# A change to a kernel

A Trainium2 kernel in Tile. Each change is traced through the code before it is run; then its result is given, and at the end why.

## The inputs

From the reference program:

~~~python
kernel_name = 'mk_xattn_seq_d4_seqx_r4_b829f0'
~~~

The reference program's inputs, by name, type and shape:

~~~text
x: float32 [8, 100, 512]
ctx_2048: float32 [8, 361, 512]
mask_Bx1xSxS2_ff0: float32 [8, 1, 100, 361]
L0_xattn_Wq: float32 [512, 512]
L0_xattn_bq: float32 [512]
L0_xattn_Wk: float32 [512, 128]
L0_xattn_bk: float32 [128]
L0_xattn_Wv: float32 [512, 128]
L0_xattn_bv: float32 [128]
L0_xattn_Wo: float32 [512, 512]
L0_xattn_bo: float32 [512]
L0_xattn_gamma: float32 [512]
L0_xattn_beta: float32 [512]
L1_xattn_ln1_w: float32 [512]
L1_xattn_ln1_b: float32 [512]
L1_xattn_ln2_w: float32 [512]
L1_xattn_ln2_b: float32 [512]
L1_xattn_maa_x: float32 [512]
L1_xattn_maa_w: float32 [512]
L1_xattn_maa_k: float32 [512]
L1_xattn_maa_v: float32 [512]
L1_xattn_maa_r: float32 [512]
L1_xattn_maa_g: float32 [512]
L1_xattn_maa_w1: float32 [512, 160]
L1_xattn_maa_w2: float32 [5, 32, 512]
L1_xattn_time_decay: float32 [512]
L1_xattn_decay_w1: float32 [512, 64]
L1_xattn_decay_w2: float32 [64, 512]
L1_xattn_faaaa: float32 [32, 16, 1]
L1_xattn_Wr: float32 [512, 512]
L1_xattn_Wk: float32 [512, 512]
L1_xattn_Wv: float32 [512, 512]
L1_xattn_Wg: float32 [512, 512]
L1_xattn_Wo: float32 [512, 512]
L1_xattn_gn_w: float32 [512]
L1_xattn_gn_b: float32 [512]
L1_xattn_fmaa_k: float32 [512]
L1_xattn_fmaa_r: float32 [512]
L1_xattn_fWk: float32 [512, 512]
L1_xattn_fWr: float32 [512, 512]
L1_xattn_fWv: float32 [512, 512]
L2_xattn_w_q: float32 [512, 512]
L2_xattn_w_k: float32 [512, 512]
L2_xattn_w_v: float32 [512, 512]
L2_xattn_w_o: float32 [512, 512]
L2_xattn_alpha: float32 []
L3_xattn_ln1_scale: float32 [512]
L3_xattn_ln1_offset: float32 [512]
L3_xattn_wq1: float32 [512, 2048]
L3_xattn_bq1: float32 [2048]
L3_xattn_wk1: float32 [512, 2048]
L3_xattn_bk1: float32 [2048]
L3_xattn_wv1: float32 [512, 2048]
L3_xattn_bv1: float32 [2048]
L3_xattn_wo1: float32 [2048, 512]
L3_xattn_bo1: float32 [512]
L3_xattn_bias_k1: float32 [1, 1, 16, 128]
L3_xattn_bias_v1: float32 [1, 1, 16, 128]
L3_xattn_ln2_scale: float32 [512]
L3_xattn_ln2_offset: float32 [512]
L3_xattn_wq2: float32 [512, 2048]
L3_xattn_bq2: float32 [2048]
L3_xattn_wk2: float32 [512, 2048]
L3_xattn_bk2: float32 [2048]
L3_xattn_wv2: float32 [512, 2048]
L3_xattn_bv2: float32 [2048]
L3_xattn_wo2: float32 [2048, 512]
L3_xattn_bo2: float32 [512]
L3_xattn_bias_k2: float32 [1, 1, 16, 128]
L3_xattn_bias_v2: float32 [1, 1, 16, 128]
L3_xattn_ln_mlp_scale: float32 [512]
L3_xattn_ln_mlp_offset: float32 [512]
L3_xattn_w_fc1: float32 [512, 2048]
L3_xattn_b_fc1: float32 [2048]
L3_xattn_w_fc2: float32 [2048, 512]
L3_xattn_b_fc2: float32 [512]
~~~

## The kernel

This version passes the check below. Parts that the changes do not touch are left out, as marked.

~~~python
from contextlib import ExitStack
import numpy as np
import concourse.bass as bass
import concourse.tile as tile
from concourse import mybir
from concourse._compat import with_exitstack
from concourse.masks import make_identity
F32 = mybir.dt.float32
AF = mybir.ActivationFunctionType
ALU = mybir.AluOpType
AX = mybir.AxisListType
PSUM = bass.MemoryType.PSUM
P = 128
B, L, C, S = 8, 100, 512, 361
T = B * L
NC = C // P
HB = B // 2
HT = HB * L
BLK = ((0, 128), (128, 128), (256, S - 256))
KB = 121
FLT_MAX = 3.4028234663852886e38
PV = [
# ... lines 23 to 33 left out
PV_AT, PV_N = {}, 0
# ... lines 35 to 37 left out
RV = [
# ... lines 39 to 41 left out
RV_AT, RV_N = {}, 0
# ... lines 43 to 46 left out
def kernel_body(ctx: ExitStack, tc: tile.TileContext, d: dict, out: bass.AP):
    nc = tc.nc
    const = ctx.enter_context(tc.tile_pool(name="const", bufs=1))
    xpool = ctx.enter_context(tc.tile_pool(name="xres", bufs=1))
    ident = const.tile([P, P], F32, tag="ident", name="ident")
    make_identity(nc, ident)
    pv = const.tile([P, PV_N], F32, tag="pv", name="pv")
    nc.sync.dma_start(out=pv, in_=d["pvec"])
    eps6 = const.tile([P, 1], F32, tag="eps6", name="eps6")
    nc.vector.memset(eps6, 1e-6)
    eps5 = const.tile([P, 1], F32, tag="eps5", name="eps5")
    nc.vector.memset(eps5, 1e-5)
    alpha = const.tile([P, 1], F32, tag="alpha", name="alpha")
    mv = const.tile([L, B, 2], F32, tag="mv", name="mv")
    rstd = const.tile([L, B], F32, tag="rstd", name="rstd")
    def col(name, c):
        at = PV_AT[name] + c
        return pv[:, at : at + 1]
    def row_bcast(dst, name, parts, lo=0, n=None):
        at, size = RV_AT[name]
        n = size if n is None else n
        nc.sync.dma_start(out=dst, in_=d["rvec"][0:1, at + lo : at + lo + n].to_broadcast([parts, n]))
    row_bcast(alpha, "L2_xattn_alpha", P)
    x = [xpool.tile([L, C], F32, tag=f"x{b}", name=f"x{b}") for b in range(B)]
    def load(pool, name, k, n, tag, lo=None):
        t = pool.tile([P, k, n], F32, tag=tag, name=tag)
        src = d[name] if lo is None else d[name][:, lo : lo + n]
        nc.sync.dma_start(out=t, in_=src.rearrange("(c p) n -> p c n", p=P))
        return t
    def mm_sum(dst, pairs):
        for i, (lt, r) in enumerate(pairs):
            nc.tensor.matmul(dst, lhsT=lt, rhs=r, start=(i == 0), stop=(i == len(pairs) - 1))
    def stats(pool, b, into=None):
        st = pool.tile([L, 6], F32, tag="bnst", name="bnst")
        nc.vector.bn_stats(st, x[b])
        nc.vector.bn_aggr((mv if into is None else into)[:, b, :], st)
    def finish_stats(eps):
        nc.scalar.activation(rstd, mv[:, :, 1], AF.Sqrt, bias=eps[:L], scale=1.0)
        nc.vector.reciprocal(rstd, rstd)
    def normalized(dst, b):
        nc.vector.tensor_scalar(
            dst, x[b], mv[:, b, 0:1], rstd[:, b : b + 1], ALU.subtract, ALU.mult
        )
    def to_channels(dst, rows, psum, tag, scale=None, offset=None):
        for h in range(2):
            tiles = [rows(b) for b in range(h * HB, (h + 1) * HB)]
            for c in range(NC):
                pt = psum.tile([P, 512], F32, tag=tag, name="pt")
                for i, t in enumerate(tiles):
                    nc.tensor.transpose(pt[:, i * L : (i + 1) * L], t[:, c * P : (c + 1) * P], ident[:L, :L])
                o = dst[:, c, h * HT : (h + 1) * HT]
                if scale is None:
                    nc.scalar.copy(o, pt[:, :HT])
                else:
                    nc.scalar.activation(o, pt[:, :HT], AF.Identity, scale=col(scale, c), bias=col(offset, c))
    def layer_norm_half(dst, h, pool, psum, tag, scale, offset, bufs=2):
# ... lines 103 to 108 left out
        for i, b in enumerate(bs):
            t = pool.tile([L, C], F32, tag="xhat", name="xhat", bufs=bufs)
            normalized(t, b)
            pt = psum.tile([P, 512], F32, tag=tag, name="pt")
# ... lines 113 to 119 left out
    def layer_norm_channels(dst, pool, psum, tag, scale, offset):
        for b in range(B):
            stats(pool, b)
        finish_stats(eps5)
        def rows(b):
            t = pool.tile([L, C], F32, tag="xhat", name="xhat", bufs=4)
            normalized(t, b)
            return t
        to_channels(dst, rows, psum, tag, scale, offset)
    def transpose_probs(psum, pool, pr, n2):
        pt = psum.tile([P, 512], F32, tag="tp", name="pt")
        for k, n in enumerate((128, 128, n2)):
            nc.tensor.transpose(pt[:n, k * L : (k + 1) * L], pr[:, k * 128 : k * 128 + n], ident[:L, :L])
        at = pool.tile([P, 3, L], F32, tag="probT", name="probT")
        nc.vector.tensor_copy(at[:, 0:2, :].rearrange("p k l -> p (k l)"), pt[:, : 2 * L])
        nc.scalar.copy(at[:n2, 2, :], pt[:n2, 2 * L : 3 * L])
        return at
    NH = 16
    prep = ctx.enter_context(tc.tile_pool(name="prep", bufs=1))
    def prepare(layer, tmp):
        wx = prep.tile([P, NC, NH], F32, tag=f"wx{layer}", name="wx")
        for h in range(NH):
            wq = tmp.tile([P, NC, P], F32, tag="wqx", name="wqx")
            nc.sync.dma_start(out=wq, in_=d[f"L3_xattn_wq{layer}"][h])
            kb = tmp.tile([P, 2, P], F32, tag="kb", name="kb")
# ... lines 145 to 151 left out
        hv = tmp.tile([NH, 3, P], F32, tag="hv", name="hv")
# ... lines 153 to 155 left out
        ch = prep.tile([NH, 1], F32, tag=f"ch{layer}", name="ch")
        nc.vector.tensor_reduce(ch, hv[:, 0], AX.X, ALU.add)
        dv = prep.tile([P, NH], F32, tag=f"dv{layer}", name="dv")
        at, bt = PV_AT[f"L3_xattn_bias_v{layer}"], PV_AT[f"L3_xattn_bv{layer}"]
# ... lines 160 to 163 left out
    folded = ctx.enter_context(tc.tile_pool(name="folded", bufs=1, space=bass.MemoryType.DRAM))
    carry = wctx.enter_context(tc.tile_pool(name="carry", bufs=1))
    mv1 = const.tile([L, B, 2], F32, tag="mv1", name="mv1")
    rstd1 = const.tile([L, B], F32, tag="rstd1", name="rstd1")
    groups = ((0, 1, 2, 3), (4, 5, 6), (7,))
    wpool = wctx.enter_context(tc.tile_pool(name="w", bufs=4))
    with ExitStack() as es:
        p1 = es.enter_context(tc.tile_pool(name="l0_1", bufs=1))
        p2 = es.enter_context(tc.tile_pool(name="l0_2", bufs=2))
        p4 = es.enter_context(tc.tile_pool(name="l0_4", bufs=4))
        ps = es.enter_context(tc.tile_pool(name="l0_ps", bufs=2, space=PSUM))
        NPAIR, PROWS, QR = 4, 800, 115
        row_tiles = [(r, min(QR, PROWS - r)) for r in range(0, PROWS, QR)]
        HV = 17
        keys3 = (0, KB, S - KB)
        wk = load(p1, "L0_xattn_Wk", NC, P, "wk")
        qmask = p1.tile([P, 2], F32, tag="qmask", name="qmask")
        nc.sync.dma_start(out=qmask, in_=d["qmask"])
        kT = p1.tile([P, B, S], F32, tag="kT", name="kT")
        v = p1.tile([KB, B, 3, 8 * HV + 16], F32, tag="v", name="v")
        nc.gpsimd.memset(v, 1.0)
        qb = p1.tile([P, 4, 2], F32, tag="qb", name="qb")
# ... lines 186 to 190 left out
        def evict0(o, i):
            turn0[0] += 1
            if turn0[0] % 2:
                nc.scalar.copy(o, i)
            else:
                nc.vector.tensor_copy(o, i)
        def keys_values(b):
            cx = p2.tile([P, NC, S], F32, tag="cx", name="cx")
# ... lines 199 to 202 left out
            if b == 0:
                wq = load(wpool, "L0_xattn_Wq", NC, C, "w")
                xT = carry.tile([P, NC, T], F32, tag="xa", name="xT")
                nc.sync.dma_start(out=xT, in_=d["xT"].rearrange("(c p) t -> p c t", p=P))
                wv = load(p1, "L0_xattn_Wv", NC, P, "wv")
                bv = p1.tile([P, P], F32, tag="bv", name="bv")
                row_bcast(bv, "L0_xattn_bv", P)
            if b == 1:
# ... lines 211 to 213 left out
                bo = p1.tile([L, C], F32, tag="bo", name="bo")
                row_bcast(bo, "L0_xattn_bo", L)
                gamma = p1.tile([L, C], F32, tag="gamma", name="gamma")
                row_bcast(gamma, "L0_xattn_gamma", L)
                beta = p1.tile([L, C], F32, tag="beta", name="beta")
                row_bcast(beta, "L0_xattn_beta", L)
            pk = ps.tile([P, 512], F32, tag="av", name="pk")
# ... lines 221 to 223 left out
            pw = ps.tile([P, 512], F32, tag="av", name="pw")
# ... lines 225 to 234 left out
        def queries(b, qz):
            for g in range(4):
                if g == 2:
                    yield
                pq = ps.tile([P, 512], F32, tag="av", name="pq")
# ... lines 240 to 250 left out
        def masks(b):
            tiles = []
            for r0, n in row_tiles:
                mk = p2.tile([QR, S], F32, tag="mask", name="mask", bufs=6)
# ... lines 255 to 263 left out
        def scores(b, t, qz):
            r0, n = row_tiles[t]
            banks = []
            for p in range(NPAIR):
                ch = slice(32 * p, 32 * p + 32)
                sc = ps.tile([P, 512], F32, tag="sc", name="sc", bufs=4)
# ... lines 270 to 276 left out
        def softmaxed(t, sc, mk):
            n = row_tiles[t][1]
            pr = p4.tile([QR, S], F32, tag="pr", name="pr", bufs=6)
            nm = p4.tile([QR, 1], F32, tag="nm", name="nm", bufs=6)
            nc.vector.tensor_tensor_reduce(
                out=pr[:n], in0=sc[:n, :S], in1=mk[t][:n], scale=-1.0, scalar=FLT_MAX,
                op0=ALU.add, op1=ALU.min, accum_out=nm[:n],
            )
            nc.scalar.activation(pr[:n], pr[:n], AF.Exp, bias=nm[:n], scale=-1.0)
            return pr
        def turned(t, p, pr, at):
            r0, n = row_tiles[t]
            pt = ps.tile([P, 512], F32, tag="tp", name="pt")
            for k, lo in enumerate(keys3):
                nc.tensor.transpose(pt[:KB, k * n : (k + 1) * n], pr[:n, lo : lo + KB], ident[:n, :n])
            turn0[0] = p
            evict0(at[:, :, r0 : r0 + n], pt[:KB, : 3 * n].rearrange("p (k r) -> p k r", r=n))
        def finish(bs):
            cols = slice(bs[0], bs[-1] + 1)
            nc.scalar.activation(rstd[:, cols], mv[:, cols, 1], AF.Sqrt, bias=eps6[:L], scale=1.0)
            nc.vector.reciprocal(rstd[:, cols], rstd[:, cols])
            for b in bs:
                yield
                nc.vector.scalar_tensor_tensor(x[b], x[b], mv[:, b, 0:1], gamma, ALU.subtract, ALU.mult)
                nc.vector.scalar_tensor_tensor(x[b], x[b], rstd[:, b : b + 1], beta, ALU.mult, ALU.add)
                stats(p2, b, mv1)
            nc.scalar.activation(rstd1[:, cols], mv1[:, cols, 1], AF.Sqrt, bias=eps5[:L], scale=1.0)
            nc.vector.reciprocal(rstd1[:, cols], rstd1[:, cols])
        def values(b, par, ats, y):
            av = ps.tile([P, 512], F32, tag="av", name="av")
# ... lines 307 to 313 left out
            ac = p2.tile([P, HT], F32, tag="ac", name="ac", bufs=1)
            evict0(ac, av[:, :HT])
            yield
            pt = ps.tile([P, 512], F32, tag="av", name="pty")
# ... lines 318 to 320 left out
            rs = p2.tile([L, 4, NPAIR], F32, tag="rs", name="rs")
# ... lines 322 to 329 left out
            pt = ps.tile([P, 512], F32, tag="av", name="pty")
            for c in range(NC):
                nc.tensor.transpose(pt[:, c * L : (c + 1) * L], y[:, c * P : (c + 1) * P], ident[:L, :L])
            yT = p2.tile([P, NC, L], F32, tag="yT", name="yT", bufs=1)
            nc.scalar.copy(yT.rearrange("p c l -> p (c l)"), pt[:, :HT])
            yield
            po = ps.tile([P, 512], F32, tag="av", name="po")
# ... lines 337 to 344 left out
        def fold(left, right, dst):
            a, b_ = load(wpool, left, NC, C, "w"), load(wpool, right, NC, C, "w")
            for c in range(NC):
                pt = ps.tile([P, 512], F32, tag="av", name="pf")
                mm_sum(pt, [(a[:, i, c * P : (c + 1) * P], b_[:, i, :]) for i in range(NC)])
                t = p2.tile([P, C], F32, tag="fo", name="fo", bufs=1)
                nc.scalar.copy(t, pt)
                nc.sync.dma_start(out=dst[:, c, :], in_=t)
                yield
        wqk_d = folded.tile([P, NC, C], F32, tag="wqk", name="wqk_d")
        wvo_d = folded.tile([P, NC, C], F32, tag="wvo", name="wvo_d")
        folding = iter(())
        def advance():
            for g in list(steps):
                try:
                    next(g)
                except StopIteration:
                    steps.remove(g)
        def start(gen):
            steps.append(gen)
        def whole(gen):
            for _ in gen:
                pass
        def new_queries(b):
            qzs[b] = p2.tile([P, 2, 2, 4, L], F32, tag="qz", name="qz")
            return queries(b, qzs[b])
        ordered = {mybir.EngineType.PE, mybir.EngineType.DVE, mybir.EngineType.Activation}
        with tc.manual_schedule(engines=ordered):
# ... lines 373 to 375 left out
            for b in range(B):
                mk = masks(b)
                ats = [p2.tile([KB, 3, PROWS], F32, tag="at", name="at", bufs=6) for _ in range(NPAIR)]
                y = p2.tile([L, C], F32, tag="y", name="y", bufs=1)
# ... lines 380 to 408 left out
    UB, UT = 2, 2 * L
    with ExitStack() as es:
        p1 = es.enter_context(tc.tile_pool(name="l1_1", bufs=1))
        pb = es.enter_context(tc.tile_pool(name="l1_2", bufs=2))
        ps = es.enter_context(tc.tile_pool(name="l1_ps", bufs=3, space=PSUM))
        def const_tile(name, shape, src=None):
            t = p1.tile(shape, F32, tag=name, name=name)
            nc.sync.dma_start(out=t, in_=d[name] if src is None else src)
            return t
        wts = {j: load(wpool, f"L1_xattn_W{j}", NC, C, "w") for j in "kv"}
# ... lines 419 to 422 left out
        dw1 = load(p1, "L1_xattn_decay_w1", NC, 64, "dw1")
        dw2 = const_tile("dw2", [64, C], d["L1_xattn_decay_w2"])
# ... lines 425 to 431 left out
        wfk = load(p1, "L1_xattn_fWk", NC, C, "wfk")
        wfr = load(p1, "L1_xattn_fWr", NC, C, "wfr")
        wfv = load(p1, "L1_xattn_fWv", NC, C, "wfv")
        xa = carry.tile([P, NC, T], F32, tag="xa", name="xa")
        def bank(name="pm"):
            return ps.tile([P, 512], F32, tag="m", name=name)
        def four(name="four"):
            return ps.tile([P, 4, 512], F32, tag="sp", name=name, bufs=1)
        def two(t):
            return t[:, : 2 * UT].rearrange("p (c t) -> p c t", c=2)
        def wide(name, bufs=5):
            return pb.tile([P, NC, UT], F32, tag="mix", name=name, bufs=bufs)
        def split(t):
            return t.rearrange("p c (b l) -> p c b l", l=L)
        def normed(u, means, rs, scale, offset):
            us = slice(u * UT, (u + 1) * UT)
            pair = [bank("pn") for _ in range(2)]
            for i in range(UB):
                b = u * UB + i
                t = carry.tile([L, C], F32, tag="xhat", name="xhat", bufs=2)
                nc.vector.tensor_scalar(t, x[b], means[:, b, 0:1], rs[:, b : b + 1], ALU.subtract, ALU.mult)
                for c in range(NC):
                    at = (c % 2) * UT + i * L
                    nc.tensor.transpose(pair[c // 2][:, at : at + L], t[:, c * P : (c + 1) * P], ident[:L, :L])
            for c in range(NC):
                nc.scalar.activation(
                    xa[:, c, us], two(pair[c // 2])[:, c % 2], AF.Identity, scale=col(scale, c), bias=col(offset, c)
                )
            return xa[:, :, us]
        def shifted(u, xu, which):
            sx = pb.tile([P, NC, UT], F32, tag="sx", name="sx")
            s4, d4 = split(xu), split(sx)
            nc.gpsimd.tensor_tensor(d4[:, :, :, 1:L], s4[:, :, :, 0 : L - 1], s4[:, :, :, 1:L], ALU.subtract)
            nc.gpsimd.tensor_tensor(
                d4[:, :, :, 0], first[:, which, :, u * UB : (u + 1) * UB], s4[:, :, :, 0], ALU.subtract
            )
            return sx
        def mixed_by(sx, xu, name):
            m = wide("mix")
            for c in range(NC):
                nc.vector.scalar_tensor_tensor(m[:, c], sx[:, c], col(name, c), xu[:, c], ALU.mult, ALU.add)
            return m
        def through(w, m, evict_to):
            for h in range(2):
                pp = bank("pp")
                for i in range(2):
                    c = 2 * h + i
                    mm_sum(two(pp)[:, i], [(w[:, k, c * P : (c + 1) * P], m[:, k]) for k in range(NC)])
                evict_to(slice(2 * h, 2 * h + 2), two(pp))
        def prescan(u):
            xu = normed(u, mv1, rstd1, "L1_xattn_ln1_w", "L1_xattn_ln1_b")
            sx = shifted(u, xu, 1)
            m = mixed_by(sx, xu, "L1_xattn_maa_x")
            pt = bank("pt")
            for lo, n in ((0, 128), (128, 32)):
                at = lo // 128 * UT
                mm_sum(pt[:n, at : at + UT], [(w1[:, c, lo : lo + n], m[:, c]) for c in range(NC)])
            ta = pb.tile([P, UT], F32, tag="ta", name="ta")
            tb = pb.tile([32, UT], F32, tag="tb", name="tb")
            nc.scalar.activation(ta, pt[:, :UT], AF.Tanh)
            nc.scalar.activation(tb, pt[:32, UT : 2 * UT], AF.Tanh)
            mixes = {j: wide("mix") for j in "wkvr"}
            for h in range(2):
                pm = four("pm")
                for i in range(2):
                    for j in range(4):
# ... lines 498 to 502 left out
                for j, which in enumerate("wkvr"):
                    for i in range(2):
                        c = 2 * h + i
                        nc.vector.scalar_tensor_tensor(
                            mixes[which][:, c], pm[:, j, i * UT : (i + 1) * UT],
                            col(f"L1_xattn_maa_{which}", c), sx[:, c], ALU.add, ALU.mult,
                        )
            for which in "wkvr":
                nc.gpsimd.tensor_tensor(mixes[which], mixes[which], xu, ALU.add)
            wT = pb.tile([P, NC, UB, L], F32, tag="wT", name="wT")
            nc.gpsimd.memset(wT[:, :, :, 0:1], 0.0)
            pd = bank("pd")
            mm_sum(pd[:64, :UT], [(dw1[:, c], mixes["w"][:, c]) for c in range(NC)])
            dt = pb.tile([64, UT], F32, tag="dt", name="dt", bufs=1)
            nc.scalar.activation(dt, pd[:64, :UT], AF.Tanh)
            e = wide("e")
            for h in range(2):
                pw = bank("pw")
                for i in range(2):
                    c = 2 * h + i
                    nc.tensor.matmul(
                        two(pw)[:, i], lhsT=dw2[:, c * P : (c + 1) * P], rhs=dt, start=True, stop=True
                    )
                for i in range(2):
                    c = 2 * h + i
                    nc.scalar.activation(
                        e[:, c], two(pw)[:, i], AF.Exp, bias=col("L1_xattn_time_decay", c), scale=1.0
                    )
            nc.scalar.activation(wT[:, :, :, 1:L], split(e)[:, :, :, 0 : L - 1], AF.Exp, scale=-1.0)
            out = {"w": wT}
            for which in "vkr":
                t = pb.tile([P, NC, UT], F32, tag=which, name=which)
                through(wts[which], mixes[which], lambda cs, pp: nc.scalar.copy(t[:, cs], pp))
                out[which] = t
            mg = wide("mix")
            for h in range(2):
                pm = bank("pmg")
# ... lines 540 to 549 left out
            nc.gpsimd.tensor_tensor(mg, mg, xu, ALU.add)
            g = pb.tile([P, NC, UT], F32, tag="g", name="g", bufs=1)
            through(wts["g"], mg, lambda cs, pp: nc.scalar.activation(g[:, cs], pp, AF.Silu))
            out["g"] = g
            return out
        def scan(u, r, k, v, w, g):
            y = pb.tile([P, NC, UT], F32, tag="y", name="y", bufs=1)
            pvar = None
            for c in range(NC):
                i2 = c % 2
                kb = k[:, c].rearrange("p (b l) -> p b l", l=L)
                wd = pb.tile([P, 4, UT], F32, tag="wd", name="wd", bufs=1)
# ... lines 562 to 564 left out
                if i2 == 0:
                    py = ps.tile([P, 512], F32, tag="py", name="py", bufs=1)
                for i in range(4):
# ... lines 568 to 573 left out
                    a = pb.tile([P, 4, UB, L], F32, tag="a", name="a")
# ... lines 575 to 581 left out
                    st = pb.tile([P, 4, UT], F32, tag="st", name="st")
# ... lines 583 to 592 left out
                if i2 == 0:
                    pu = bank("pu")
                ruk = pb.tile([P, UT], F32, tag="ruk", name="ruk")
# ... lines 596 to 599 left out
                if i2 == 0:
                    continue
                cs = slice(c - 1, c + 1)
                nc.vector.tensor_tensor(y[:, cs], two(pu), v[:, cs], ALU.mult)
                nc.vector.tensor_tensor(y[:, cs], two(py), y[:, cs], ALU.add)
                pg = bank("pg")
                for i in range(2):
                    nc.tensor.matmul(two(pg)[:, i], lhsT=heads[:, 1], rhs=y[:, c - 1 + i], start=True, stop=True)
                nc.vector.tensor_tensor(y[:, cs], y[:, cs], two(pg), ALU.subtract)
                sq = pb.tile([P, 2, UT], F32, tag="sq", name="sq", bufs=1)
                nc.scalar.activation(sq, y[:, cs], AF.Square)
                if c == 1:
                    pvar = bank("pvar")
                for i in range(2):
                    at = 32 * (c - 1 + i)
                    nc.tensor.matmul(pvar[at : at + 32, :UT], lhsT=pick8, rhs=sq[:, i], start=True, stop=True)
            sd = pb.tile([P, UT], F32, tag="sd", name="sd", bufs=1)
            nc.scalar.activation(sd, pvar[:, :UT], AF.Sqrt, bias=eps5, scale=1.0)
            nc.vector.reciprocal(sd, sd)
            rs = four("rs")
            for c in range(NC):
# ... lines 621 to 629 left out
            return y
        def after(u, y):
            bs = range(u * UB, (u + 1) * UB)
            for i, b in enumerate(bs):
                po = bank("po")
                mm_sum(po[:L, :], [(y[:, c, i * L : (i + 1) * L], wo1[:, c, :]) for c in range(NC)])
                nc.vector.tensor_tensor(x[b], po[:L, :], x[b], ALU.add)
                stats(pb, b)
            cols = slice(u * UB, (u + 1) * UB)
            nc.scalar.activation(rstd[:, cols], mv[:, cols, 1], AF.Sqrt, bias=eps5[:L], scale=1.0)
            nc.vector.reciprocal(rstd[:, cols], rstd[:, cols])
            xu = normed(u, mv, rstd, "L1_xattn_ln2_w", "L1_xattn_ln2_b")
            sx = shifted(u, xu, 0)
            xk = mixed_by(sx, xu, "L1_xattn_fmaa_k")
            xr = mixed_by(sx, xu, "L1_xattn_fmaa_r")
            kk = wide("kk")
            through(wfk, xk, lambda cs, pp: nc.scalar.activation(kk[:, cs], pp, AF.Relu))
            nc.gpsimd.tensor_tensor(kk, kk, kk, ALU.mult)
            for i, b in enumerate(bs):
                ts_ = slice(i * L, (i + 1) * L)
                pr = bank("pr")
                mm_sum(pr[:L, :], [(xr[:, c, ts_], wfr[:, c, :]) for c in range(NC)])
                rr = pb.tile([L, C], F32, tag="rr", name="rr", bufs=1)
                nc.scalar.activation(rr, pr[:L, :], AF.Sigmoid)
                pf = bank("pf")
                mm_sum(pf[:L, :], [(kk[:, c, ts_], wfv[:, c, :]) for c in range(NC)])
                nc.vector.tensor_tensor(rr, pf[:L, :], rr, ALU.mult)
                nc.gpsimd.tensor_tensor(x[b], x[b], rr, ALU.add)
        for u in range(B // UB):
            after(u, scan(u, **prescan(u)))
    with ExitStack() as es:
        p1 = es.enter_context(tc.tile_pool(name="l2_1", bufs=1))
        p2 = es.enter_context(tc.tile_pool(name="l2_2", bufs=2))
        p4 = es.enter_context(tc.tile_pool(name="l2_4", bufs=4))
        ps = es.enter_context(tc.tile_pool(name="l2_ps", bufs=2, space=PSUM))
        wqk = wpool.tile([P, NC, C], F32, tag="w", name="w")
        nc.sync.dma_start(out=wqk, in_=wqk_d)
        wvo = wpool.tile([P, NC, C], F32, tag="w", name="w")
        nc.sync.dma_start(out=wvo, in_=wvo_d)
        xT = p1.tile([P, NC, T], F32, tag="xT", name="xT")
        qk = p1.tile([P, NC, T], F32, tag="qk", name="qk")
        zT = p1.tile([P, NC, T], F32, tag="zT", name="zT")
        to_channels(xT, lambda b: x[b], ps, "tp")
        def through(dst, src, w, scale, hh=(0, 1)):
            for h in hh:
                hs = slice(h * HT, (h + 1) * HT)
                for c in range(NC):
                    pp = ps.tile([P, 512], F32, tag="mm", name="pp")
                    mm_sum(pp[:, :HT], [(w[:, i, c * P : (c + 1) * P], src[:, i, hs]) for i in range(NC)])
                    nc.scalar.activation(dst[:, c, hs], pp[:, :HT], AF.Copy, scale=scale)
        added[1] = prepare(1, p1)
        through(qk, xT, wqk, 1.0 / float(np.sqrt(np.float32(C))))
        def scores(b):
            cx = p2.tile([P, NC, S], F32, tag="cx", name="cx")
            nc.sync.dma_start(
                out=cx, in_=d["ctxT"][:, b * S : (b + 1) * S].rearrange("(c p) s -> p c s", p=P)
            )
            cr = p2.tile([P, 3, C], F32, tag="cr", name="cr", bufs=3)
            nc.sync.dma_start(out=cr[:, 0:2, :], in_=d["ctx_2048"][b, 0:256].rearrange("(k p) n -> p k n", p=P))
            nc.sync.dma_start(out=cr[: S - 256, 2, :], in_=d["ctx_2048"][b, 256:S])
            sc = ps.tile([P, 512], F32, tag="sc", name="sc")
            mm_sum(sc[:L, :S], [(qk[:, c, b * L : (b + 1) * L], cx[:, c, :]) for c in range(NC)])
            return softmax(sc, S, p4) + (cr,)
        def softmax(sc, n, pool):
            nm = pool.tile([L, 1], F32, tag="nm", name="nm")
            nc.vector.tensor_reduce(nm, sc[:L, :n], AX.X, ALU.max, negate=True)
            pr = pool.tile([L, n], F32, tag="pr", name="pr")
            ss = pool.tile([L, 1], F32, tag="ss", name="ss")
            nc.scalar.activation(pr, sc[:L, :n], AF.Exp, bias=nm, scale=1.0, accum_out=ss)
            nc.vector.reciprocal(ss, ss)
            nc.vector.tensor_scalar(pr, pr, ss, None, ALU.mult)
            return (pr,)
        def mixed(b, pr, cr):
            at = transpose_probs(ps, p4, pr, BLK[2][1])
            pz = ps.tile([P, 512], F32, tag="mm", name="pz")
            for c in range(NC):
                mm_sum(
                    pz[:, c * L : (c + 1) * L],
                    [(cr[:n, k, c * P : (c + 1) * P], at[:n, k, :]) for k, (_, n) in enumerate(BLK)],
                )
            nc.scalar.copy(
                zT[:, :, b * L : (b + 1) * L], pz[:, :HT].rearrange("p (c l) -> p c l", l=L)
            )
        def outputs(h):
            for b in range(h * HB, (h + 1) * HB):
                po = ps.tile([P, 512], F32, tag="mm", name="po")
                mm_sum(po[:L, :], [(zT[:, c, b * L : (b + 1) * L], wvo[:, c, :]) for c in range(NC)])
                nc.vector.scalar_tensor_tensor(x[b], po[:L, :], alpha[:L], x[b], ALU.mult, ALU.add)
        before = None
# ... lines 719 to 728 left out
    ROWS = NH * L
    TR = 124
    tiles_of_rows = [(r, min(TR, ROWS - r)) for r in range(0, ROWS, TR)]
    NT = len(tiles_of_rows)
    blocks = (range(0, 3), range(3, 6), range(6, 9), range(9, 13))
    qscale = 1.0 / float(np.sqrt(np.float32(P)))
    with ExitStack() as es:
        big = es.enter_context(tc.tile_pool(name="l3_big", bufs=1))
        p2 = es.enter_context(tc.tile_pool(name="l3_2", bufs=2))
        p4 = es.enter_context(tc.tile_pool(name="l3_4", bufs=3))
        one = es.enter_context(tc.tile_pool(name="l3_1", bufs=1))
        pw = es.enter_context(tc.tile_pool(name="l3_w", bufs=4))
        ps = es.enter_context(tc.tile_pool(name="l3_ps", bufs=2, space=PSUM))
        dram = es.enter_context(tc.tile_pool(name="l3_dram", bufs=2, space=bass.MemoryType.DRAM))
        qz = big.tile([P, HB, NC, ROWS], F32, tag="qz", name="qz")
        probs = [big.tile([P, 3 * KB], F32, tag=f"pr{i}", name=f"pr{i}") for i in range(3)]
# ... lines 745 to 747 left out
        def evict(o, i):
            turn[0] += 1
            if turn[0] % 2:
                nc.scalar.copy(o, i)
            else:
                nc.vector.tensor_copy(o, i)
        def head_tile(name, layer, h, tag, shape):
            t = pw.tile(shape, F32, tag=tag, name=tag)
            nc.sync.dma_start(out=t, in_=d[f"L3_xattn_{name}{layer}"][h])
            return t
        def added_scores(hT, wx, ch):
            pe = ps.tile([P, 512], F32, tag="sc", name="pe")
            mm_sum(pe[:NH, :HT], [(wx[:, c, :], hT[:, c, :]) for c in range(NC)])
            eT = p2.tile([NH, HT], F32, tag="q", name="eT", bufs=3)
            nc.vector.tensor_scalar(eT, pe[:NH, :HT], ch, qscale, ALU.add, ALU.mult)
            ed = dram.tile([HB, ROWS], F32, tag="ed", name="ed")
# ... lines 764 to 766 left out
            er = p2.tile([NT * HB, TR], F32, tag="er", name="er", bufs=1)
# ... lines 768 to 772 left out
            pt = ps.tile([P, 512], F32, tag="sc", name="pt")
            nc.tensor.transpose(pt[:TR, : NT * HB], er, ident[: NT * HB, : NT * HB])
            ep = p2.tile([TR, NT * HB], F32, tag="ep", name="ep", bufs=1)
            nc.vector.tensor_copy(ep, pt[:TR, : NT * HB])
            return ep
        def project_queries(layer, hT, added):
            ep, ahead = None, None
            def through_keys(h, q, wk):
                for c in range(NC):
                    pk = ps.tile([P, 512], F32, tag=("mm", "sc")[c % 2], name="pk", bufs=2)
                    nc.tensor.matmul(pk[:, :HT], lhsT=wk[:, c * P : (c + 1) * P], rhs=q, start=True, stop=True)
                    evict(qz[:, :, c, h * L : (h + 1) * L], pk[:, :HT].rearrange("p (b l) -> p b l", l=L))
            for h in range(NH):
                wq = head_tile("wq", layer, h, "wa", [P, NC, P])
                wk = head_tile("wk", layer, h, "wb", [P, C])
                pq = ps.tile([P, 512], F32, tag="z", name="pq", bufs=2)
                mm_sum(pq[:, :HT], [(wq[:, c, :], hT[:, c, :]) for c in range(NC)])
                q = p2.tile([P, HT], F32, tag="q", name="q", bufs=3)
# ... lines 791 to 800 left out
        def attend(b, i, ep, pd):
            cT = p2.tile([P, NC, S], F32, tag="cT", name="cT")
            nc.sync.dma_start(out=cT, in_=d["ctxTb"][b])
            cr = p2.tile([KB, 3, C], F32, tag="cr", name="cr")
            nc.sync.dma_start(out=cr, in_=d["ctxR"][b])
            for block in blocks:
                r0 = tiles_of_rows[block[0]][0]
                n = sum(tiles_of_rows[t][1] for t in block)
                at = p2.tile([KB, 3, 484], F32, tag="at", name="at")
                for t in block:
                    lo, r = tiles_of_rows[t]
                    sc = ps.tile([P, 512], F32, tag="sc", name="sc")
# ... lines 813 to 815 left out
                    nm = p4.tile([P, 1], F32, tag="nm", name="nm")
                    nc.vector.tensor_reduce(nm[:r], sc[:r, : S + 1], AX.X, ALU.max, negate=True)
                    pr = probs[(i * NT + t) % 3]
                    ss = p4.tile([P, 1], F32, tag="ss", name="ss")
# ... lines 820 to 824 left out
                    pt = ps.tile([P, 512], F32, tag="tp", name="pt")
# ... lines 826 to 833 left out
                for c in range(NC):
                    pz = ps.tile([P, 512], F32, tag="z", name="pz")
# ... lines 836 to 843 left out
        def project_outputs(layer, half, pd, dv):
            oT = big.tile([P, NC, HT], F32, tag="oT", name="oT")
            heads, wos = [], []
            for h in range(NH):
                wv = head_tile("wv", layer, h, "wa", [P, NC, P])
                wos.append(head_tile("wo", layer, h, "wb", [P, C]))
                u = p2.tile([P, HB, L], F32, tag="u", name="u")
# ... lines 851 to 856 left out
                pa = ps.tile([P, 512], F32, tag="mm", name="pa", bufs=2)
                mm_sum(pa[:, :HT], [(wv[:, c, :], qz[:, :, c, h * L : (h + 1) * L]) for c in range(NC)])
                aT = p2.tile([P, HT], F32, tag="aT", name="aT", bufs=3)
                nc.vector.tensor_tensor(aT, pa[:, :HT], u.rearrange("p b l -> p (b l)"), ALU.add)
                heads.append(aT)
                if h % 2 == 1:
                    for c in range(NC):
                        po = ps.tile([P, 512], F32, tag="mm", name="po", bufs=2)
# ... lines 865 to 874 left out
            for i in range(HB):
                b = half * HB + i
                pt = ps.tile([P, 512], F32, tag="tp", name="pt")
# ... lines 878 to 880 left out
        def normalize(layer, half):
            hT = one.tile([P, NC, HT], F32, tag="hT", name="hT")
            layer_norm_half(hT, half, p2, ps, "tp", f"L3_xattn_ln{layer}_scale", f"L3_xattn_ln{layer}_offset")
            return hT
        steps = [(layer, half) for layer in (1, 2) for half in range(2)]
        hT = normalize(*steps[0])
        for n, (layer, half) in enumerate(steps):
# ... lines 888 to 891 left out
            pd = dram.tile([HB, ROWS], F32, tag="pd", name="pd")
# ... lines 893 to 897 left out
    FF = 2048
    with ExitStack() as es:
        p1 = es.enter_context(tc.tile_pool(name="mlp_1", bufs=1))
        p2 = es.enter_context(tc.tile_pool(name="mlp_2", bufs=2))
        p4 = es.enter_context(tc.tile_pool(name="mlp_4", bufs=4))
        ps = es.enter_context(tc.tile_pool(name="mlp_ps", bufs=4, space=PSUM))
        w1 = [load(p1, "L3_xattn_w_fc1", NC, C, f"fc1_{i}", lo=i * C) for i in range(FF // C)]
        w2 = p1.tile([P, FF // P, C], F32, tag="fc2", name="fc2")
        nc.sync.dma_start(out=w2, in_=d["L3_xattn_w_fc2"].rearrange("(c p) n -> p c n", p=P))
        b2 = p1.tile([L, C], F32, tag="b2", name="b2")
        row_bcast(b2, "L3_xattn_b_fc2", L)
        hT = p1.tile([P, NC, T], F32, tag="hT", name="hT")
# ... lines 910 to 912 left out
        for h in range(2):
            hs = slice(h * HT, (h + 1) * HT)
            gT = p2.tile([P, FF // P, HT], F32, tag="gT", name="gT")
            for f in range(FF // P):
                i, lo = f // NC, (f % NC) * P
                pp = ps.tile([P, 512], F32, tag="a", name="pp")
                mm_sum(pp[:, :HT], [(w1[i][:, c, lo : lo + P], hT[:, c, hs]) for c in range(NC)])
                nc.scalar.activation(gT[:, f, :], pp[:, :HT], AF.Gelu, bias=col("L3_xattn_b_fc1", f), scale=1.0)
            for b in range(h * HB, (h + 1) * HB):
                lo = (b - h * HB) * L
                po = ps.tile([P, 512], F32, tag="b", name="po")
# ... lines 924 to 936 left out
    def by_group(w):
        return w.reshape(-1, 8, 4, 16).transpose(0, 2, 1, 3).reshape(-1, C)
# ... lines 939 to 947 left out
        rows = [a[f"L3_xattn_{n}{i}"].reshape(16, P) for n in ("bias_k", "bk", "bq")]
# ... lines 949 to 955 left out
    def by_key(w):
        return w.reshape(-1, NC, 8, 16).transpose(0, 1, 3, 2).reshape(-1, C)
# ... lines 958 to 987 left out
def kernel(**inputs):
# ... lines 989 to 992 left out
    for name, arr in _layouts(inputs).items():
        arrays[f"in_{name}"] = arr
        aps[name] = nc.dram_tensor(f"in_{name}", arr.shape, mybir.dt.from_np(arr.dtype), kind="ExternalInput").ap()
    out = nc.dram_tensor("out_0", (B, L, C), F32, kind="ExternalOutput").ap()
# ... lines 997 to 1001 left out
~~~

## The check

Each version is built for the chip and then run in the instruction-level simulator with its race detector on. The run must end, and the outputs must be finite and agree with the reference within bounds. A version can fail by a data race, a semaphore race, a deadlock, NaN or inf, wrong values, a read of memory that it has not written, or a refusal by the build. The simulator fills memory that was never written with NaN and refuses most reads of bytes that still belong to an earlier tile. Tile gives a tile its slot at its first write; tiles of one tag take their slots in the order in which the code first writes them, while other ready work may be reordered; a deadlock over slots is found when the kernel is built.

## Change 1, to the kernel above

~~~diff
--- before.py
+++ after.py
@@ -407,6 +407,7 @@
             while steps:
                 advance()
     UB, UT = 2, 2 * L
+    L1_ORDERED = {mybir.EngineType.PE}
     with ExitStack() as es:
         p1 = es.enter_context(tc.tile_pool(name="l1_1", bufs=1))
         pb = es.enter_context(tc.tile_pool(name="l1_2", bufs=2))
@@ -432,9 +433,8 @@
         wfk = load(p1, "L1_xattn_fWk", NC, C, "wfk")
         wfr = load(p1, "L1_xattn_fWr", NC, C, "wfr")
         wfv = load(p1, "L1_xattn_fWv", NC, C, "wfv")
-        xa = carry.tile([P, NC, T], F32, tag="xa", name="xa")
-        def bank(name="pm"):
-            return ps.tile([P, 512], F32, tag="m", name=name)
+        def bank(name="pm", tag="m", bufs=2):
+            return ps.tile([P, 512], F32, tag=tag, name=name, bufs=bufs)
         def four(name="four"):
             return ps.tile([P, 4, 512], F32, tag="sp", name=name, bufs=1)
         def two(t):
@@ -443,8 +443,9 @@
             return pb.tile([P, NC, UT], F32, tag="mix", name=name, bufs=bufs)
         def split(t):
             return t.rearrange("p c (b l) -> p c b l", l=L)
-        def normed(u, means, rs, scale, offset):
-            us = slice(u * UT, (u + 1) * UT)
+        def normed(u, means, rs, scale, offset, out):
+            xu = pb.tile([P, NC, UT], F32, tag="xu", name="xu", bufs=3)
+            out.append(xu)
             pair = [bank("pn") for _ in range(2)]
             for i in range(UB):
                 b = u * UB + i
@@ -455,9 +456,9 @@
                     nc.tensor.transpose(pair[c // 2][:, at : at + L], t[:, c * P : (c + 1) * P], ident[:L, :L])
             for c in range(NC):
                 nc.scalar.activation(
-                    xa[:, c, us], two(pair[c // 2])[:, c % 2], AF.Identity, scale=col(scale, c), bias=col(offset, c)
-                )
-            return xa[:, :, us]
+                    xu[:, c], two(pair[c // 2])[:, c % 2], AF.Identity, scale=col(scale, c), bias=col(offset, c)
+                )
+            yield
         def shifted(u, xu, which):
             sx = pb.tile([P, NC, UT], F32, tag="sx", name="sx")
             s4, d4 = split(xu), split(sx)
@@ -466,11 +467,9 @@
                 d4[:, :, :, 0], first[:, which, :, u * UB : (u + 1) * UB], s4[:, :, :, 0], ALU.subtract
             )
             return sx
-        def mixed_by(sx, xu, name):
-            m = wide("mix")
+        def mixed_by(m, sx, xu, name):
             for c in range(NC):
                 nc.vector.scalar_tensor_tensor(m[:, c], sx[:, c], col(name, c), xu[:, c], ALU.mult, ALU.add)
-            return m
         def through(w, m, evict_to):
             for h in range(2):
                 pp = bank("pp")
@@ -478,18 +477,25 @@
                     c = 2 * h + i
                     mm_sum(two(pp)[:, i], [(w[:, k, c * P : (c + 1) * P], m[:, k]) for k in range(NC)])
                 evict_to(slice(2 * h, 2 * h + 2), two(pp))
-        def prescan(u):
-            xu = normed(u, mv1, rstd1, "L1_xattn_ln1_w", "L1_xattn_ln1_b")
+                yield
+        def prescan(u, out):
+            got = []
+            yield from normed(u, mv1, rstd1, "L1_xattn_ln1_w", "L1_xattn_ln1_b", got)
+            xu = got[0]
             sx = shifted(u, xu, 1)
-            m = mixed_by(sx, xu, "L1_xattn_maa_x")
+            yield
+            m = wide("mix")
+            mixed_by(m, sx, xu, "L1_xattn_maa_x")
+            yield
             pt = bank("pt")
             for lo, n in ((0, 128), (128, 32)):
                 at = lo // 128 * UT
                 mm_sum(pt[:n, at : at + UT], [(w1[:, c, lo : lo + n], m[:, c]) for c in range(NC)])
-            ta = pb.tile([P, UT], F32, tag="ta", name="ta")
-            tb = pb.tile([32, UT], F32, tag="tb", name="tb")
+            ta = pb.tile([P, UT], F32, tag="ta", name="ta", bufs=1)
+            tb = pb.tile([32, UT], F32, tag="tb", name="tb", bufs=1)
             nc.scalar.activation(ta, pt[:, :UT], AF.Tanh)
             nc.scalar.activation(tb, pt[:32, UT : 2 * UT], AF.Tanh)
+            yield
             mixes = {j: wide("mix") for j in "wkvr"}
             for h in range(2):
                 pm = four("pm")
@@ -507,33 +513,9 @@
                             mixes[which][:, c], pm[:, j, i * UT : (i + 1) * UT],
                             col(f"L1_xattn_maa_{which}", c), sx[:, c], ALU.add, ALU.mult,
                         )
+                yield
             for which in "wkvr":
                 nc.gpsimd.tensor_tensor(mixes[which], mixes[which], xu, ALU.add)
-            wT = pb.tile([P, NC, UB, L], F32, tag="wT", name="wT")
-            nc.gpsimd.memset(wT[:, :, :, 0:1], 0.0)
-            pd = bank("pd")
-            mm_sum(pd[:64, :UT], [(dw1[:, c], mixes["w"][:, c]) for c in range(NC)])
-            dt = pb.tile([64, UT], F32, tag="dt", name="dt", bufs=1)
-            nc.scalar.activation(dt, pd[:64, :UT], AF.Tanh)
-            e = wide("e")
-            for h in range(2):
-                pw = bank("pw")
-                for i in range(2):
-                    c = 2 * h + i
-                    nc.tensor.matmul(
-                        two(pw)[:, i], lhsT=dw2[:, c * P : (c + 1) * P], rhs=dt, start=True, stop=True
-                    )
-                for i in range(2):
-                    c = 2 * h + i
-                    nc.scalar.activation(
-                        e[:, c], two(pw)[:, i], AF.Exp, bias=col("L1_xattn_time_decay", c), scale=1.0
-                    )
-            nc.scalar.activation(wT[:, :, :, 1:L], split(e)[:, :, :, 0 : L - 1], AF.Exp, scale=-1.0)
-            out = {"w": wT}
-            for which in "vkr":
-                t = pb.tile([P, NC, UT], F32, tag=which, name=which)
-                through(wts[which], mixes[which], lambda cs, pp: nc.scalar.copy(t[:, cs], pp))
-                out[which] = t
             mg = wide("mix")
             for h in range(2):
                 pm = bank("pmg")
@@ -547,14 +529,43 @@
                     nc.vector.scalar_tensor_tensor(
                         mg[:, c], two(pm)[:, i], col("L1_xattn_maa_g", c), sx[:, c], ALU.add, ALU.mult
                     )
+            yield
+            wT = pb.tile([P, NC, UB, L], F32, tag="wT", name="wT")
+            nc.gpsimd.memset(wT[:, :, :, 0:1], 0.0)
             nc.gpsimd.tensor_tensor(mg, mg, xu, ALU.add)
-            g = pb.tile([P, NC, UT], F32, tag="g", name="g", bufs=1)
-            through(wts["g"], mg, lambda cs, pp: nc.scalar.activation(g[:, cs], pp, AF.Silu))
+            pd = bank("pd")
+            mm_sum(pd[:64, :UT], [(dw1[:, c], mixes["w"][:, c]) for c in range(NC)])
+            dt = pb.tile([64, UT], F32, tag="dt", name="dt", bufs=1)
+            nc.scalar.activation(dt, pd[:64, :UT], AF.Tanh)
+            yield
+            out.update(w=wT)
+            for which in "vkr":
+                t = pb.tile([P, NC, UT], F32, tag=which, name=which)
+                yield from through(wts[which], mixes[which], lambda cs, pp: nc.scalar.copy(t[:, cs], pp))
+                out[which] = t
+            for h in range(2):
+                pw = bank("pw")
+                for i in range(2):
+                    c = 2 * h + i
+                    nc.tensor.matmul(
+                        two(pw)[:, i], lhsT=dw2[:, c * P : (c + 1) * P], rhs=dt, start=True, stop=True
+                    )
+                for i in range(2):
+                    c = 2 * h + i
+                    nc.scalar.activation(
+                        two(pw)[:, i], two(pw)[:, i], AF.Exp, bias=col("L1_xattn_time_decay", c), scale=1.0
+                    )
+                nc.scalar.activation(
+                    wT[:, 2 * h : 2 * h + 2, :, 1:L], split(two(pw))[:, :, :, 0 : L - 1], AF.Exp, scale=-1.0
+                )
+                yield
+            g = pb.tile([P, NC, UT], F32, tag="g", name="g", bufs=2)
             out["g"] = g
-            return out
-        def scan(u, r, k, v, w, g):
-            y = pb.tile([P, NC, UT], F32, tag="y", name="y", bufs=1)
-            pvar = None
+            yield from through(wts["g"], mg, lambda cs, pp: nc.scalar.activation(g[:, cs], pp, AF.Silu))
+        def scan(u, out, r, k, v, w, g):
+            y = pb.tile([P, NC, UT], F32, tag="y", name="y", bufs=2)
+            out.update(y=y, g=g)
+            sd = pb.tile([P, UT], F32, tag="sd", name="sd", bufs=1)
             for c in range(NC):
                 i2 = c % 2
                 kb = k[:, c].rearrange("p (b l) -> p b l", l=L)
@@ -590,32 +601,38 @@
                             two(py)[32 * q : 32 * q + 32, i2], lhsT=gather[:, i], rhs=st[:, q],
                             start=(i == 0), stop=(i == 3),
                         )
+                    if i < 3:
+                        yield
                 if i2 == 0:
-                    pu = bank("pu")
+                    pu = bank("pu", "n", 1)
                 ruk = pb.tile([P, UT], F32, tag="ruk", name="ruk")
                 nc.vector.scalar_tensor_tensor(
                     ruk, r[:, c], col("L1_xattn_faaaa", c), k[:, c], ALU.mult, ALU.mult
                 )
                 nc.tensor.matmul(two(pu)[:, i2], lhsT=heads[:, 0], rhs=ruk, start=True, stop=True)
                 if i2 == 0:
+                    yield
                     continue
                 cs = slice(c - 1, c + 1)
                 nc.vector.tensor_tensor(y[:, cs], two(pu), v[:, cs], ALU.mult)
                 nc.vector.tensor_tensor(y[:, cs], two(py), y[:, cs], ALU.add)
-                pg = bank("pg")
+                pg = bank("pg", "n", 1)
                 for i in range(2):
                     nc.tensor.matmul(two(pg)[:, i], lhsT=heads[:, 1], rhs=y[:, c - 1 + i], start=True, stop=True)
                 nc.vector.tensor_tensor(y[:, cs], y[:, cs], two(pg), ALU.subtract)
                 sq = pb.tile([P, 2, UT], F32, tag="sq", name="sq", bufs=1)
                 nc.scalar.activation(sq, y[:, cs], AF.Square)
-                if c == 1:
-                    pvar = bank("pvar")
+                pvar = bank("pvar", "n", 1)
                 for i in range(2):
                     at = 32 * (c - 1 + i)
                     nc.tensor.matmul(pvar[at : at + 32, :UT], lhsT=pick8, rhs=sq[:, i], start=True, stop=True)
-            sd = pb.tile([P, UT], F32, tag="sd", name="sd", bufs=1)
-            nc.scalar.activation(sd, pvar[:, :UT], AF.Sqrt, bias=eps5, scale=1.0)
+                rows = slice(32 * (c - 1), 32 * (c + 1))
+                nc.scalar.activation(sd[rows], pvar[rows, :UT], AF.Sqrt, bias=eps5[rows], scale=1.0)
+                if c == 1:
+                    yield
             nc.vector.reciprocal(sd, sd)
+            out.update(sd=sd)
+        def after(u, y, g, sd):
             rs = four("rs")
             for c in range(NC):
                 qs = slice(32 * c, 32 * c + 32)
@@ -627,23 +644,28 @@
                 nc.vector.scalar_tensor_tensor(
                     y[:, c], y[:, c], col("L1_xattn_gn_b", c), g[:, c], ALU.add, ALU.mult
                 )
-            return y
-        def after(u, y):
+            yield
             bs = range(u * UB, (u + 1) * UB)
             for i, b in enumerate(bs):
                 po = bank("po")
                 mm_sum(po[:L, :], [(y[:, c, i * L : (i + 1) * L], wo1[:, c, :]) for c in range(NC)])
                 nc.vector.tensor_tensor(x[b], po[:L, :], x[b], ALU.add)
                 stats(pb, b)
+                yield
             cols = slice(u * UB, (u + 1) * UB)
             nc.scalar.activation(rstd[:, cols], mv[:, cols, 1], AF.Sqrt, bias=eps5[:L], scale=1.0)
             nc.vector.reciprocal(rstd[:, cols], rstd[:, cols])
-            xu = normed(u, mv, rstd, "L1_xattn_ln2_w", "L1_xattn_ln2_b")
+            yield
+            got = []
+            yield from normed(u, mv, rstd, "L1_xattn_ln2_w", "L1_xattn_ln2_b", got)
+            xu = got[0]
             sx = shifted(u, xu, 0)
-            xk = mixed_by(sx, xu, "L1_xattn_fmaa_k")
-            xr = mixed_by(sx, xu, "L1_xattn_fmaa_r")
-            kk = wide("kk")
-            through(wfk, xk, lambda cs, pp: nc.scalar.activation(kk[:, cs], pp, AF.Relu))
+            yield
+            xk, xr, kk = y, sx, xu
+            mixed_by(xk, sx, xu, "L1_xattn_fmaa_k")
+            mixed_by(xr, sx, xu, "L1_xattn_fmaa_r")
+            yield
+            yield from through(wfk, xk, lambda cs, pp: nc.scalar.activation(kk[:, cs], pp, AF.Relu))
             nc.gpsimd.tensor_tensor(kk, kk, kk, ALU.mult)
             for i, b in enumerate(bs):
                 ts_ = slice(i * L, (i + 1) * L)
@@ -651,12 +673,41 @@
                 mm_sum(pr[:L, :], [(xr[:, c, ts_], wfr[:, c, :]) for c in range(NC)])
                 rr = pb.tile([L, C], F32, tag="rr", name="rr", bufs=1)
                 nc.scalar.activation(rr, pr[:L, :], AF.Sigmoid)
+                yield
                 pf = bank("pf")
                 mm_sum(pf[:L, :], [(kk[:, c, ts_], wfv[:, c, :]) for c in range(NC)])
                 nc.vector.tensor_tensor(rr, pf[:L, :], rr, ALU.mult)
                 nc.gpsimd.tensor_tensor(x[b], x[b], rr, ALU.add)
-        for u in range(B // UB):
-            after(u, scan(u, **prescan(u)))
+                if i == 0:
+                    yield
+        NU, STEPS = B // UB, 16
+        ready, done = [{} for _ in range(NU)], [{} for _ in range(NU)]
+        with tc.manual_schedule(engines=L1_ORDERED):
+            for _ in prescan(0, ready[0]):
+                pass
+            for u in range(NU + 1):
+                others = []
+                if u + 1 < NU:
+                    others.append((prescan(u + 1, ready[u + 1]), 21))
+                if u > 0:
+                    others.append((after(u - 1, **done[u - 1]), 15))
+                if u == NU:
+                    for gen, _ in others:
+                        for _ in gen:
+                            pass
+                    break
+                s, counts = 0, [0] * len(others)
+                for _ in scan(u, done[u], **ready[u]):
+                    s += 1
+                    for j, (gen, n) in enumerate(others):
+                        while counts[j] * STEPS < s * n:
+                            counts[j] += 1
+                            next(gen, None)
+                for j, (gen, n) in enumerate(others):
+                    k = counts[j]
+                    for _ in gen:
+                        k += 1
+                    assert k <= n + 2, (k, n)
     with ExitStack() as es:
         p1 = es.enter_context(tc.tile_pool(name="l2_1", bufs=1))
         p2 = es.enter_context(tc.tile_pool(name="l2_2", bufs=2))
~~~

### Trace

1. The diff by hunk.
 - `L1_ORDERED = {PE}` is added.
 - `xa` in `carry` goes. `bank` gains tag and bufs: "m" with 2, "n" with 1.
 - `normed` becomes a generator that fills `xu` (pb, tag "xu", bufs 3, [128,4,200]).
 - `mixed_by` takes its destination. `through` and `prescan` become generators; "ta"/"tb" drop to bufs 1.
 - The decay block moves after `mg`; `e` goes and the exponentials run in PSUM in `pw`; "g" gets 2 slots.
 - `scan` becomes a generator: "y" gets 2 slots, `sd` is declared early, `pu`/`pg`/`pvar` use "n", and `pvar` is made per channel pair.
 - The `rs` block moves into `after`, which reuses y, sx and xu as xk, xr and kk.
 - The driver interleaves scan(u), prescan(u+1) and after(u-1) with PE in code order.

2. PSUM. A bank is 2 KiB per partition. "m" takes 2, "n" 1, "sp" [P,4,512] takes 4 and "py" 1, which is 8 of 8; before it was 3+4+1. This fits exactly, provided no unseen line adds a tag.

3. SBUF growth. A [128,4,200] fp32 tile is 3200 B per partition. xu adds 9600, y and g add 3200 each, ta and tb lose 800 each: +14400 B. The "xa" slot is still held by L0's `xT` tag, so nothing returns there. Printed sums: pb is 16000 (mix) + 9600 + 6400 (sx) + 1600 + 6400 (wT) + 800 + 19200 (v,k,r) + 6400 (g) + 6400 (y) + 3200 (wd) + 12800 (a, st) + 1600 + 800 + 1600 + 2048 = 94848. The x tiles are 16384, carry 16896, wpool 32768, the three f weights 24576, dw1/dw2 3072. Together 188544 B against about 212992 usable. The remaining constants (w1, wo1, heads, gather and others) are partly in left-out lines, so no total can be formed. About 24 KB is left for them; one further [P,4,512] weight takes 8 KB. The space question stays open but leans towards fitting.

4. Driver counts. scan yields 3+1 for c=0, 1 and 2, and 3 for c=3: 15. prescan's printed yields: normed 1, shifted 2, mixed 3, tanh 4, two `pm` 6, mg 7, pd 8, v/k/r 14, pw 16, g 18. after: rs 1, po 3, stats 4, normed 5, shifted 6, mixed 7, through 9, pr 10, end of i=0 11, pr 12. At s=15, `counts[j] * STEPS < s * n` ends prescan's count at 20 and after's at 15. `next(gen, None)` tolerates an exhausted generator. The asserts ask k <= 23 and k <= 17, and both hold.

5. Names passed. `ready[u]` holds w, v, k, r, g once prescan(u) is drained, and matches `scan(u, out, r, k, v, w, g)`. `done[u]` gets y and g at the first step and sd at the last; `after(u - 1, **done[u - 1])` is built in the next trip, when all three are present. u=0 has prescan(1) only, u=3 has after(2) only, u=4 drains after(3) and breaks. The lambda's late-bound `t` is harmless: `yield from` finishes before `t` is rebound.

6. Could sd with one slot deadlock? sd_u is first written by the Sqrt at c=1, after s=4 and later steps. It waits for the rs matmuls that read sd_{u-1}. At s=1 after's count satisfies 0 < 15, so its first step, with those matmuls, precedes in PE order. They need "sp", whose previous holder was consumed by DVE work earlier in code. No cycle arises on the printed lines.

7. Split `pvar`. c=1 writes partitions 0 and 32 upward and reads rows 0:64; c=3 writes 64 and 96 upward and reads 64:128. `rows = slice(32 * (c - 1), 32 * (c + 1))` matches, and eps5 is written on all 128. Every row of sd is therefore written before `nc.vector.reciprocal(sd, sd)`; no unwritten PSUM row is read, although `pvar` is now two tiles.

8. "n" order: pu, pg, pvar for each pair. pu spans the yield between c=0 and c=1, but no other "n" tile is first written in between. pg's slot waits for the multiply by `two(pu)`, whose result pg's own matmul needs anyway. pvar follows the subtraction of pg. The chain closes without a later tile being needed.

9. "m" with two slots. normed fills both `pn` banks in one step, and the four ACT reads follow in the same step. Each later tile has its reader before the next yield: pt by Tanh, pp by its eviction, pr by Sigmoid before `yield`. pr(1)'s Sigmoid needs rr(0) freed, which needs pf(0), earlier on PE. pmg's reader writes mg, whose "mix" slot is the first m's, freed by the w1 matmuls earlier. Parts of the pm and pmg blocks are left out.

10. Rings. "mix" with 5: m, w, k, v, r fill it, mg takes m's slot; next trip m takes w's, freed by the previous pd and so on, all drained. "xu" with 3: p2 and a0 live together while p1 is finished after its mg add. "sx" with 2: one for prescan, one for after. g_{u+2} is written late in scan(u+1), when after(u)'s first step has already read g_u. v, k, r and wT have one generation read by scan and one filled. y_u and y_{u-1} occupy separate slots.

11. In-place reuse in after. `mixed_by(xk, sx, xu, ...)` overwrites y after the po matmuls read it; Tile records that WAR. `mixed_by(xr, sx, xu, ...)` then overwrites sx element by element, after xk used it. Relu writes kk = xu only after xr has read xu, since its input xk and the tracked WAR order it. Values are unchanged.

12. Exp inside PSUM. ACT reads and writes fp32 `two(pw)`; the Trainium skill's page "PSUM — Partial Sum Buffer" allows 4-byte ScalarE writes. The second Exp reads [128,2,2,99] and writes wT positions 1..99 of its two channels; the memset fills position 0. Each h covers two channels, so wT is complete. No later matmul accumulates onto that bank's data: each new group has start=True.

13. Accumulation over yields. py's group over i runs with other banks' matmuls between. The same page makes clearing per bank and quadrant, so other banks cannot disturb it; i2=0 finishes before i2=1 starts.

14. x conflicts. after(u-1) writes x of its two batches; prescan(u+1) reads other batches with mv1/rstd1 columns finished in L0. They are disjoint tiles. The left-out lines 498-502, 540-549 and 562-592 are not judged.

15. Weighing: no certain fault on the printed lines. The riskiest new access is sd's single slot shared between scan(u) and after(u-1), closed by the first `next` at s=1 placing the rs matmuls ahead. The residual risks are the SBUF total and slot waits through unseen lines. The forecast is a pass.

Verdict before the run: it passes the check (chance of passing: 80 in 100).

### Result

The version passed the check.

## Why change 1 passed

A near version deadlocked:

~~~text
DeadlockException: Deadlock detected!
Tile w_6233 (needed by I-6234, InstDMACopy from kernel.py::718) is waiting for a slot of tag 'w' (without tag= or offset=, a tile's tag is its name) of pool 'w' (bufs=4); all of that tag's slots are held by w_3777, w_3779, w_3793, w_3795.
Tile ruk_4640 (needed by I-4641, InstTensorScalarPtr from kernel.py::609) is waiting for a slot of tag 'ruk' (without tag= or offset=, a tile's tag is its name) of pool 'l1_2' (bufs=2); all of that tag's slots are held by ruk_4396, ruk_4488.
[cut]
~~~

From that version to this one:

~~~diff
--- before.py
+++ after.py
@@ -566,5 +566,5 @@
             y = pb.tile([P, NC, UT], F32, tag="y", name="y", bufs=2)
             out.update(y=y, g=g)
-            pvar = None
+            sd = pb.tile([P, UT], F32, tag="sd", name="sd", bufs=1)
             for c in range(NC):
                 i2 = c % 2
@@ -623,13 +623,12 @@
                 sq = pb.tile([P, 2, UT], F32, tag="sq", name="sq", bufs=1)
                 nc.scalar.activation(sq, y[:, cs], AF.Square)
-                if c == 1:
-                    pvar = bank("pvar", "n", 1)
+                pvar = bank("pvar", "n", 1)
                 for i in range(2):
                     at = 32 * (c - 1 + i)
                     nc.tensor.matmul(pvar[at : at + 32, :UT], lhsT=pick8, rhs=sq[:, i], start=True, stop=True)
+                rows = slice(32 * (c - 1), 32 * (c + 1))
+                nc.scalar.activation(sd[rows], pvar[rows, :UT], AF.Sqrt, bias=eps5[rows], scale=1.0)
                 if c == 1:
                     yield
-            sd = pb.tile([P, UT], F32, tag="sd", name="sd", bufs=1)
-            nc.scalar.activation(sd, pvar[:, :UT], AF.Sqrt, bias=eps5, scale=1.0)
             nc.vector.reciprocal(sd, sd)
             out.update(sd=sd)
~~~

The tightest place is tag "n", with one slot shared by `pu`, `pg` and `pvar`. For each channel pair they are first written in that order, twice per scan. `pvar = bank("pvar", "n", 1)` now makes a fresh tile per pair, and `nc.scalar.activation(sd[rows], pvar[rows, :UT], ...)` reads it inside the pair, so the c=1 slot is free before c=2 writes the next `pu`. Rows 0:64 and 64:128 together fill `sd` before its reciprocal.

The near version made one `pvar` at c=1 and read it after the loop. It held the only slot while c=2's `pu` waited for it. The Sqrt that would free it came after the c=3 matmuls into the same `pvar`, which need y built from that `pu`: a cycle. The message's wait on `ruk` (both slots held) fits: the matmuls that read `ruk` write `pu`, so they likely never issue. The 'w' wait of a later load is likely downstream. The message is cut and does not name the `pvar` wait.

The rule, from the code and the slot semantics, is that a slot is freed only after its tile's last access. The kernel before change 1 held `pvar` across the loop too, but in tag "m" with three slots.

On a chip. No chip run of this version is shown, and a pass in the simulator leaves that open.

The trace in hindsight. The forecast was right. Step 8 decided it, with step 7 for the split rows: it walked `pu`, `pg`, `pvar`, though it never stated the handoff from `pvar` to the next pair's `pu`, and step 15 ranked `sd` as riskiest instead. Step 3's listed terms do add up to 94848, but the list leaves out the two small "bnst" slots (24 B per partition each, before padding) that `stats(pb, b)` takes from the same pool, so its total is slightly low. The pass settles the doubts on SBUF space (step 3) and on slot waits (steps 6, 9 and 15). Steps 3, 9 and 14 leaned on or set aside left-out lines.

To carry over. When several tiles are moved onto a one-slot tag, check for each that its last reader comes before the next first write of that tag in code order, including across loop trips. A tile kept open over the loop blocks the next trip's tile.
